# A change to a kernel

A Trainium2 kernel in raw Bass. Each change is traced through the code before it is run; then its result is given, and at the end why.

## The inputs

From the reference program:

~~~python
kernel_name = 'mk_decoder_postln_d2_seqx_r4_93d3ae'
~~~

The reference program's inputs, by name, type and shape:

~~~text
x: float32 [4, 512, 256]
ctx_1024: float32 [4, 512, 256]
mask_BxSxS2_bk1: bool [4, 512, 512]
L0_attn_fwd_in_proj_w: float32 [1024, 256]
L0_attn_fwd_conv_w: float32 [512, 4]
L0_attn_fwd_conv_b: float32 [512]
L0_attn_fwd_x_proj_w: float32 [48, 512]
L0_attn_fwd_dt_proj_w: float32 [512, 16]
L0_attn_fwd_dt_proj_b: float32 [512]
L0_attn_fwd_A_log: float32 [512, 16]
L0_attn_fwd_D: float32 [512]
L0_attn_fwd_out_proj_w: float32 [256, 512]
L0_attn_bwd_in_proj_w: float32 [1024, 256]
L0_attn_bwd_conv_w: float32 [512, 4]
L0_attn_bwd_conv_b: float32 [512]
L0_attn_bwd_x_proj_w: float32 [48, 512]
L0_attn_bwd_dt_proj_w: float32 [512, 16]
L0_attn_bwd_dt_proj_b: float32 [512]
L0_attn_bwd_A_log: float32 [512, 16]
L0_attn_bwd_D: float32 [512]
L0_attn_bwd_out_proj_w: float32 [256, 512]
L0_attn_ln_gamma: float32 [256]
L0_attn_ln_beta: float32 [256]
L0_xattn_w_q: float32 [16, 256, 64]
L0_xattn_w_k: float32 [16, 256, 64]
L0_xattn_w_v: float32 [16, 256, 64]
L0_xattn_w_o: float32 [1024, 256]
L0_xattn_b_o: float32 [256]
L0_xattn_gamma: float32 [256]
L0_xattn_beta: float32 [256]
L0_ffn_shared_up: float32 [1, 256, 1024]
L0_ffn_shared_down: float32 [1, 1024, 256]
L0_ffn_routed_up: float32 [8, 256, 1024]
L0_ffn_routed_down: float32 [8, 1024, 256]
L0_ffn_router_w: float32 [256, 8]
L1_attn_Wq: float32 [256, 256]
L1_attn_bq: float32 [256]
L1_attn_Wk: float32 [256, 256]
L1_attn_bk: float32 [256]
L1_attn_Wv: float32 [256, 256]
L1_attn_bv: float32 [256]
L1_attn_Wo: float32 [256, 256]
L1_attn_bo: float32 [256]
L1_attn_Wq_lsr: float32 [16, 16, 32]
L1_attn_Wk_lsr: float32 [16, 16, 32]
L1_xattn_W_Q: float32 [16, 256, 16]
L1_xattn_W_K: float32 [16, 256, 16]
L1_xattn_W_V: float32 [16, 256, 16]
L1_xattn_g_w: float32 [256, 256]
L1_xattn_g_b: float32 [256]
L1_xattn_out_w: float32 [256, 256]
L1_xattn_out_b: float32 [256]
L1_ffn_t_emb: float32 [4, 256]
L1_ffn_sw1: float32 [256, 512]
L1_ffn_sb1: float32 [512]
L1_ffn_sw3: float32 [256, 512]
L1_ffn_sb3: float32 [512]
L1_ffn_sw2: float32 [512, 256]
L1_ffn_sb2: float32 [256]
L1_ffn_w1: float32 [8, 256, 256]
L1_ffn_b1: float32 [8, 256]
L1_ffn_w2: float32 [8, 256, 256]
L1_ffn_b2: float32 [8, 256]
~~~

## The kernel

This version passes the check below. Parts that the changes do not touch are left out, as marked.

~~~python
from contextlib import ExitStack
import concourse.bass as bass
import numpy as np
from concourse import mybir
F32 = mybir.dt.float32
U8 = mybir.dt.uint8
ALU = mybir.AluOpType
ACT = mybir.ActivationFunctionType
AX_X = mybir.AxisListType.X
P = 128
NB, L, D = 4, 512, 256
TOK = NB * L
NT = TOK // P
LT = L // P
KD = D // P
DI, NS, DTR = 512, 16, 16
NJ = DI // P
DBL = DTR + 2 * NS
TILES = 39
def mamba_stage(nc, d, yo_dram, bc_dram):
    with ExitStack() as ctx:
        sb = lambda name, shape, dt=F32: ctx.enter_context(nc.sbuf_tensor("m_" + name, shape, dt))
        ps = lambda name, shape: ctx.enter_context(nc.psum_tensor("m_" + name, shape, F32))
        sem = lambda name: nc.alloc_semaphore("m_" + name)
# ... lines 25 to 31 left out
        xT = sb("xT", [P, KD, L])
# ... lines 33 to 36 left out
        ident = sb("ident", [P, P])
# ... lines 38 to 55 left out
        x_loaded = sem("x_loaded")
# ... lines 57 to 82 left out
        numbers = {}
# ... lines 84 to 111 left out
        with nc.Block() as block:
# ... lines 113 to 176 left out
            def _(pe):
# ... lines 178 to 224 left out
                def state_sum(i, q):
                    n, (j, s) = QN * i + q, divmod(q, NG)
                    bank = psy[:, (NJ * i + j) % 2, :]
# ... lines 228 to 266 left out
            def _(act):
# ... lines 268 to 313 left out
                def decay(i, q):
# ... lines 315 to 321 left out
                    for e in range(NP):
                        ins = act.activation(da[:, n % 2, e, at:at + L - 1], dt[:, u, j, at:at + L - 1], ACT.Exp,
# ... lines 324 to 437 left out
def norm_stage(nc, name, x, xT, ident_dram, first=None, out=None):
    with ExitStack() as ctx:
        sb = lambda n, shape, dt=F32: ctx.enter_context(nc.sbuf_tensor(name + n, shape, dt))
        used = []
        def sem(n):
            used.append(nc.alloc_semaphore(name + n))
            return used[-1]
        ident = sb("ident", [P, P])
        eps = sb("eps", [P, 1])
# ... lines 447 to 449 left out
        if first:
            yo = sb("yo", [P, NT, D])
            gb = sb("gb", [P, 2, D])
        psT = ctx.enter_context(nc.psum_tensor(name + "psT", [P, 2, KD, L], F32))
        loaded = sem("loaded")
# ... lines 455 to 464 left out
        with nc.Block() as block:
            @block.sync
            def _(sp):
                sp.dma_start(ident[:], ident_dram).then_inc(loaded, 16)
                if first:
                    sp.dma_start(yo[:], first["yo"].rearrange("(t p) c -> p t c", p=P)).then_inc(loaded, 16)
                    sp.dma_start(x[:], first["x"].rearrange("(t p) c -> p t c", p=P)).then_inc(loaded, 16)
                    sp.dma_start(gb[:], first["gb"].partition_broadcast(P)).then_inc(loaded, 16)
                if out is not None:
                    rows = out.rearrange("(b t p) c -> b p t c", p=P, t=LT)
                    for b in range(NB):
                        sp.wait_ge(normed, LT * (b + 1))
                        sp.dma_start(rows[b], x[:, LT * b:LT * (b + 1), :]).then_inc(stored, 16)
                    sp.wait_ge(stored, 16 * NB)
            @block.gpsimd
            def _(pool):
                pool.memset(eps[:], 1e-5).then_inc(eps_ready, 1)
            @block.vector
            def _(dve):
                dve.wait_ge(loaded, 16 * LOADS)
                steps = [0]
                def link(ins):
                    steps[0] += 1
                    ins.then_inc(step, 1)
                    dve.wait_ge(step, steps[0])
                def norm(rows, n, last):
                    for t in range(LT):
                        link(dve.bn_stats(stat[:, t, :], rows[:, t, :]))
                        ins = dve.bn_aggr(mv[:, n % 2, t, :], stat[:, t, :])
                    ins.then_inc(var_ready, 1)
                    dve.wait_ge(std_ready, n + 1)
                    link(dve.reciprocal(rstd[:, n % 2, :], rstd[:, n % 2, :]))
                    for t in range(LT):
                        ins = dve.tensor_scalar(rows[:, t, :], rows[:, t, :], mv[:, n % 2, t, 0:1],
                                                rstd[:, n % 2, t:t + 1], ALU.subtract, ALU.mult)
                        if last:
                            ins.then_inc(normed, 1)
# ... lines 502 to 512 left out
            def copy_out(act, b):
                for k in range(KD):
                    act.wait_ge(turned, KD * b + k + 1)
                    act.copy(xT[:, k, b * L:(b + 1) * L], psT[:, b % 2, k, :]).then_inc(copied, 1)
            @block.scalar
            def _(act):
                act.wait_ge(eps_ready, 1)
                for b in range(NB):
                    for r in range(ROUNDS):
                        n = ROUNDS * b + r
                        act.wait_ge(var_ready, n + 1)
                        act.activation(rstd[:, n % 2, :], mv[:, n % 2, :, 1], ACT.Sqrt, bias=eps[:]).then_inc(std_ready, 1)
# ... lines 525 to 528 left out
            if out is None:
                @block.tensor
                def _(pe):
                    pe.wait_ge(loaded, 16 * LOADS)
                    for b in range(NB):
                        pe.wait_ge(normed, LT * (b + 1))
                        if b >= 2:
                            pe.wait_ge(copied, KD * (b - 1))
                        for k in range(KD):
                            for t in range(LT):
                                mm = pe.transpose(psT[:, b % 2, k, t * P:(t + 1) * P],
                                                  x[:, LT * b + t, k * P:(k + 1) * P], ident[:])
# ... lines 541 to 547 stand in the diff
    TOTAL = NB * UNITS
    with ExitStack() as ctx:
        sb = lambda name, shape, dt=F32: ctx.enter_context(nc.sbuf_tensor("c_" + name, shape, dt))
        ps = lambda name, shape: ctx.enter_context(nc.psum_tensor("c_" + name, shape, F32))
        used = []
        def sem(name):
            used.append(nc.alloc_semaphore("c_" + name))
            return used[-1]
        ident = sb("ident", [P, P])
        wq = sb("wq", [P, KD, NH * HD])
        wk = sb("wk", [P, KD, NH * HD])
        wv = sb("wv", [P, KD, NH * HD])
        wo = sb("wo", [P, NM, D])
        rows = sb("rows", [P, 3, D])
        blank = sb("blank", [P, 1, D])
# ... lines 563 to 569 stand in the diff
        pr = sb("pr", [P, 3, 2, L])
        pT = sb("pT", [P, 2, 2, LT, L])
        oT = sb("oT", [P, NM, L])
        mx = sb("mx", [P, 2, 2])
        nmx = sb("nmx", [P, 3, 2])
        spare = sb("spare", [P, 4])
        total = sb("total", [P, 4, 2])
        share = sb("share", [P, 4, 2])
# ... lines 578 to 589 stand in the diff
        blanked = sem("blanked")
        bias_ready = sem("bias_ready")
        first_full = sem("first_full")
        first_act = sem("first_act")
        first_dve = sem("first_dve")
        s_full = sem("s_full")
        s_read = sem("s_read")
# ... lines 597 to 603 left out
        o_kept = sem("o_kept")
        x_full = sem("x_full")
        x_free = sem("x_free")
        res_ready = sem("res_ready")
        step = sem("step")
# ... lines 609 to 620 stand in the diff
        for n in range(TOTAL + 8):
            b, u = divmod(n, UNITS)
            if 1 <= b < NB and u in BEHIND:
# ... lines 624 to 646 stand in the diff
                            .then_inc(ctx_loaded[(b + 1) % 2], 16)
                        sp.wait_ge(bias_ready, b + 1)
                        sp.dma_start(mask[:], d["mask"].rearrange("b (t p) k -> b p t k", p=P)[b + 1]).then_inc(mask_loaded, 16)
                    if b >= 1:
                        sp.wait_ge(added, b)
# ... lines 652 to 659 stand in the diff
                def scale(n):
                    pool.wait_ge(share_ready, n + 1)
                    for i in range(2):
                        s = pr[:, n % 3, i, :]
                        pool.tensor_scalar(s, s, share[:, n % 4, i:i + 1], None, ALU.mult).then_inc(p_scaled, 1)
                for n in range(TOTAL):
                    scale(n)
                    if n % UNITS == 24:
                        pool.wait_ge(res_loaded, 16 * (n // UNITS) + 16)
                        if n < UNITS:
# ... lines 670 to 673 left out
            def _(pe):
                def project(out, b, what, m):
                    src = ctxT[:, b % 2]
                    for k in range(KD):
                        if what == "k":
                            w, r = wk[:, k, m * P:(m + 1) * P], src[:, k, :]
                        elif what == "q":
                            w, r = wq[:, k, m * P:(m + 1) * P], xT[:, k, b * L:(b + 1) * L]
                        else:
                            w, r = src[:, k, m % LT * P:(m % LT + 1) * P], wv[:, k, m // LT * L:(m // LT + 1) * L]
                        mm = pe.matmul(out, w, r, start=(k == 0), stop=(k == KD - 1))
                    return mm
# ... lines 686 to 694 stand in the diff
                    m, t = divmod(u, LT)
                    if n >= 2:
                        pe.wait_ge(s_read, 2 * (n - 1))
                    for i in range(2):
                        at = HD * i
                        mm = pe.matmul(psS[:, 2 * (n % 2) + i, :], qT[at:at + HD, m, t * P:(t + 1) * P], kT[at:at + HD, m, :],
                                       start=True, stop=True)
                    mm.then_inc(s_full, 1)
                def turn(n):
                    for i in range(2):
# ... lines 705 to 707 left out
                        for k in range(LT):
                            mm = pe.transpose(psT[:, i, k * P:(k + 1) * P], pr[:, n % 3, i, k * P:(k + 1) * P], ident[:])
                        mm.then_inc(t_full[i], 1)
                def attend(p, k):
# ... lines 712 to 715 left out
                            pe.wait_ge(o_kept, p)
                    m = p % NM
                    for i in range(2):
                        mm = pe.matmul(psO[HD * i:HD * (i + 1), :], v[:, k, (2 * m + i) * HD:(2 * m + i + 1) * HD],
# ... lines 720 to 731 stand in the diff
                            pe.wait_ge(loaded[2], 32)
                        for m in range(NM):
                            mm = pe.matmul(psX[:, 0:D], oT[:, m, t * P:(t + 1) * P], wo[:, m, :],
                                           start=(m == 0), stop=(m == NM - 1))
                    elif u in BEHIND and b >= 1:
                        mm = project(psX[:], b, *BEHIND[u])
                    else:
                        pe.wait_ge(ctx_loaded[(b + 1) % 2], 16 * ((b + 1) // 2 + 1))
                        mm = project(psX[:], b + 1, *AHEAD[u])
                    mm.then_inc(x_full, 1)
                def needed(n):
# ... lines 743 to 757 stand in the diff
                for n in range(TOTAL + 8):
                    b, u = divmod(n, UNITS)
                    if n + 2 < TOTAL:
                        needed(n + 2)
# ... lines 762 to 764 left out
                    if LT <= n < TOTAL + LT:
                        p = n // LT - 1
                        if p >= NM and p % NM in (0, 4) and n % LT == 0:
                            pe.wait_ge(x_free, numbers[p // NM * UNITS + (19 if p % NM else -5)] + 1)
# ... lines 769 to 774 stand in the diff
                if what == "q":
                    return copy(qT[:, m, :], out, HD ** -0.5)
                return copy(v[:, m % LT, m // LT * L:(m // LT + 1) * L], out, 1.0)
            @block.scalar
            def _(act):
                copy = lambda dst, src, scale: act.activation(dst, src, ACT.Copy, scale=scale)
# ... lines 781 to 788 left out
                def keep_turned(n):
# ... lines 790 to 793 left out
                    act.copy(pT[:, p % 2, 1, :, t * P:(t + 1) * P], psT[:, 1, :].rearrange("p (k q) -> p k q", q=P))\
                        .then_inc(t_kept[1], 1)
                def keep_out(p):
                    act.wait_ge(attended, p + 1)
                    if p >= NM and p % NM == 0:
                        act.wait_ge(x_full, numbers[p // NM * UNITS + 7] + 1)
                    act.copy(oT[:, p % NM, :], psO[:]).then_inc(o_kept, 1)
                def root(b):
                    act.wait_ge(var_ready, b + 1)
                    act.activation(std[:], mv[:, :, 1], ACT.Sqrt, scale=D / (D - 1)).then_inc(std_ready, 1)
                def keep_extra(n):
# ... lines 805 to 818 stand in the diff
                    b, u = divmod(n, UNITS)
                    if n < TOTAL:
                        keep_turned(n)
                    if n + 2 < TOTAL:
                        softmax(n + 2)
                    if LT <= n < TOTAL + LT and n % LT == LT - 1:
# ... lines 825 to 842 stand in the diff
                    if u == 0:
                        dve.wait_ge(bias_ready, b + 1)
                    if n >= 3:
                        dve.wait_ge(t_full[1], n - 2)
# ... lines 847 to 853 stand in the diff
                def invert(n):
                    dve.wait_ge(p_ready, 2 * n + 2)
                    if n >= 4:
                        dve.wait_ge(p_scaled, 2 * (n - 3))
                    dve.reciprocal(share[:, n % 4, :], total[:, n % 4, :]).then_inc(share_ready, 1)
                def keep_turned(n):
# ... lines 860 to 863 left out
                    dve.tensor_copy(pT[:, p % 2, 0, :, t * P:(t + 1) * P], psT[:, 0, :].rearrange("p (k q) -> p k q", q=P))\
                        .then_inc(t_kept[0], 1)
                def keep_extra(n):
                    b, u = divmod(n, UNITS)
                    if b >= 1 and u in OUT:
                        t = OUT[u]
                        dve.wait_ge(x_full, numbers[n] + 1)
                        if t == 0:
# ... lines 872 to 877 stand in the diff
                    if use[0] == "q" or use[0] == "v" and use[1] % 2 == 1:
                        dve.wait_ge(x_full, numbers[n] + 1)
                        keep_proj(dve, copy, psX[:], to, *use).then_inc(x_free, 1)
                steps = [0]
                def link(ins):
                    steps[0] += 1
                    ins.then_inc(step, 1)
                    dve.wait_ge(step, steps[0])
                def statistics(b):
                    for t in range(LT):
                        link(dve.bn_stats(stat[:, t, :], res[:, t, :]))
                    dve.memset(spare[:, 2:3], 0.0)
                    for t in range(LT):
                        ins = dve.bn_aggr(mv[:, t, :], stat[:, t, :])
                    ins.then_inc(var_ready, 1)
                def normalise(b):
                    dve.wait_ge(std_ready, b + 1)
                    link(dve.tensor_scalar(std[:], std[:], 1e-3, None, ALU.add))
                    link(dve.reciprocal(std[:], std[:]))
                    for t in range(LT):
                        link(dve.tensor_scalar(res[:, t, :], res[:, t, :], mv[:, t, 0:1], std[:, t:t + 1],
                                               ALU.subtract, ALU.mult))
                def scale(b):
                    link(dve.tensor_tensor(res[:], res[:], rows[:, 1:2, :].broadcast_to([P, LT, D]), ALU.mult))
                def shift(b):
                    link(dve.tensor_tensor(res[:], res[:], rows[:, 2:3, :].broadcast_to([P, LT, D]), ALU.add))
                def add_to_x(b):
# ... lines 905 to 913 stand in the diff
                row_max(1)
                invert(0)
# ... lines 916 to 921 stand in the diff
                    if n < TOTAL:
# ... lines 923 to 933 stand in the diff
def moe_stage(nc, d, x, xT, xs_dram, y_dram):
    NR, F = 8, 1024
    NF = F // P
    NC = 2 * NT
    CH = NT // 2
    with ExitStack() as ctx:
        sb = lambda name, shape, dt=F32: ctx.enter_context(nc.sbuf_tensor("e_" + name, shape, dt))
        ps = lambda name, shape: ctx.enter_context(nc.psum_tensor("e_" + name, shape, F32))
        used = []
        def sem(name):
            used.append(nc.alloc_semaphore("e_" + name))
            return used[-1]
        ident = sb("ident", [P, P])
        before = sb("before", [P, 2, P])
# ... lines 948 to 984 left out
        loaded = sem("loaded")
# ... lines 986 to 1011 left out
        with nc.Block() as block:
            @block.sync
            def _(sp):
                for dst, name in ((rw, "rw"), (before, "before"), (ident, "ident")):
                    sp.dma_start(dst[:], d[name]).then_inc(loaded, 16)
                sp.dma_start(marks[:, 0:NR + NR * NC + 2 * NR + TILES], d["marks"].partition_broadcast(P)).then_inc(loaded, 16)
# ... lines 1018 to 1025 left out
                for i in range(TILES + 1):
                    if i < TILES:
                        if i >= 4:
                            sp.wait_ge(xs_full, i - 3)
                        sp.dma_start(xs[:, i % 4], xs_dram[i * P:(i + 1) * P, :]).then_inc(xs_loaded[i % 4], 16)
# ... lines 1031 to 1056 left out
            def _(pe):
# ... lines 1058 to 1097 left out
                def turn_x(i):
                    pe.wait_ge(xs_loaded[i % 4], 16 * (i // 4 + 1))
                    if i == 0:
                        pe.wait_ge(added, CH)
                    else:
                        pe.wait_ge(xsT_ready, i)
                    for k in range(KD):
                        mm = pe.transpose(psE[:, 3, k * P:(k + 1) * P], xs[:, i % 4, k * P:(k + 1) * P], ident[:])
                    mm.then_inc(xs_full, 1)
# ... lines 1107 to 1168 left out
                def link(ins):
                    count[0] += 1
                    ins.then_inc(step, 1)
                    dve.wait_ge(step, count[0])
# ... lines 1173 to 1257 left out
def causal_attention_stage(nc, d, x, xT):
    NH, HD, RANK, SLOT = 16, 16, 32, 32
    NG, QH = 4, 4
    NM = NH // QH
    UNITS = NH // 2 * LT
    TOTAL = NB * UNITS
    with ExitStack() as ctx:
        sb = lambda name, shape, dt=F32: ctx.enter_context(nc.sbuf_tensor("a_" + name, shape, dt))
        ps = lambda name, shape: ctx.enter_context(nc.psum_tensor("a_" + name, shape, F32))
        sem = lambda name: nc.alloc_semaphore("a_" + name)
        ident = sb("ident", [P, P])
# ... lines 1269 to 1272 left out
        rows = sb("rows", [P, 2, D])
# ... lines 1274 to 1278 left out
        pr = sb("pr", [P, 3, 2, L])
# ... lines 1280 to 1285 left out
        psS = ps("psS", [P, 4, L])
        psT = ps("psT", [P, 2, L])
        psO = ps("psO", [P, L])
        psX = ps("psX", [P, L])
        loaded = sem("loaded")
# ... lines 1291 to 1300 left out
        x_full = sem("x_full")
        x_free = sem("x_free")
# ... lines 1303 to 1306 left out
        PROJ = [("qk", 0), ("qk", 2), ("qkl", 0), ("qkl", NM), ("v", 0), ("v", 1), ("qkl", 1), ("qkl", NM + 1),
# ... lines 1308 to 1313 left out
        numbers = {}
# ... lines 1315 to 1331 left out
        with nc.Block() as block:
# ... lines 1333 to 1346 left out
            def _(pe):
                pe.wait_ge(loaded, 16 * LOADS)
                def project(b, i, number):
                    pe.wait_ge(x_free, number)
                    what, m = PROJ[i]
# ... lines 1352 to 1378 left out
                def turn(n):
                    pe.wait_ge(p_ready, 2 * (n + 1))
                    first, last = item(n)
# ... lines 1382 to 1580 left out
def retention_stage(nc, d, x, xT):
    NH, HD, PAD = 16, 16, 32
    HM = P // PAD
    NM = NH // HM
    with ExitStack() as ctx:
        sb = lambda name, shape, dt=F32: ctx.enter_context(nc.sbuf_tensor("r_" + name, shape, dt))
        ps = lambda name, shape: ctx.enter_context(nc.psum_tensor("r_" + name, shape, F32))
        used = []
        def sem(name):
            used.append(nc.alloc_semaphore("r_" + name))
            return used[-1]
        ident = sb("ident", [P, P])
        w = {n: sb(n, [P, KD, D]) for n in ("rv", "rk", "rq", "rg", "ro")}
        rows = sb("rows", [P, 2, D])
# ... lines 1595 to 1598 left out
        eps = sb("eps", [P, 1])
        cb = sb("cb", [P, 2, KD, L])
        v = sb("v", [P, 2, LT, NH, PAD])
        part = sb("part", [P, 2, 2, 2, D])
# ... lines 1603 to 1617 left out
        psS = ps("psS", [P, 4, L])
        psO = ps("psO", [P, L])
        psC = ps("psC", [P, L])
        loaded = [sem(f"loaded{n}") for n in range(2)]
# ... lines 1622 to 1684 left out
        with nc.Block() as block:
# ... lines 1686 to 1709 left out
            def _(pe):
# ... lines 1711 to 1743 left out
                def turn(b, n):
                    a, m = divmod(n, NM)
                    bank, full = s_bank("turn", b, n)
# ... lines 1747 to 1785 left out
                def pick_out(b, m):
                    bank = c_bank("pick", b, m)
# ... lines 1788 to 1804 left out
                def turn_r(b):
                    pe.wait_ge(r_ready, b + 1)
                    for k in range(KD):
                        bank, full = s_bank("r", b, k)
# ... lines 1809 to 1811 left out
                def out_proj(b):
                    pe.wait_ge(rT_ready, KD * (b + 1))
                    for g in range(2):
                        bank = c_bank("out", b, g)
# ... lines 1816 to 1820 left out
                def turn_x(b):
                    pe.wait_ge(normed, b + 1)
                    for k in range(KD):
                        bank, full = s_bank("x", b, k)
                        for t in range(LT):
                            mm = pe.transpose(bank[:, t * P:(t + 1) * P], x[:, b * LT + t, k * P:(k + 1) * P], ident[:])
                        mm.then_inc(full, 1)
# ... lines 1828 to 1839 left out
            def _(act):
                def from_s(*key):
                    bank, use = s_no[key]
# ... lines 1843 to 1932 left out
            def _(dve):
                steps = [0]
                def link(ins):
                    steps[0] += 1
                    ins.then_inc(step, 1)
                    dve.wait_ge(step, steps[0])
                two = lambda a: a.rearrange("p (t c) -> p t c", t=2)
                pair = lambda y, e: y.rearrange("p t (i e) -> p t i e", e=2)[:, :, :, e]
                def rotate(b, n):
# ... lines 1942 to 1954 left out
                    for t in range(2):
                        ins = dve.tensor_tensor(pad[:, a, 2 * g + t, :, 0:HD],
# ... lines 1957 to 1974 left out
                def causal(b, m, i):
                    bank, use = s_no["sim", b, m, i]
# ... lines 1977 to 1986 left out
                def statistics(b):
# ... lines 1988 to 1990 left out
                    for t in range(LT):
                        ins = dve.bn_aggr(mv[:, t, :], stat[:, t, :])
                    ins.then_inc(mv_ready, 1)
                def normalise(b):
# ... lines 1995 to 1997 left out
                    for t in range(LT):
                        ins = dve.tensor_scalar(xs[:, t, :], xs[:, t, :], mv[:, t, 0:1], rstd[:, t:t + 1], ALU.subtract, ALU.mult)
# ... lines 2000 to 2049 left out
def hashed_moe_stage(nc, d, x, xT, x_dram, out):
    NC, HS, HR = 8, 512, 256
# ... lines 2052 to 2054 left out
    with ExitStack() as ctx:
        sb = lambda name, shape, dt=F32: ctx.enter_context(nc.sbuf_tensor("h_" + name, shape, dt))
        ps = lambda name, shape: ctx.enter_context(nc.psum_tensor("h_" + name, shape, F32))
        sem = lambda name: nc.alloc_semaphore("h_" + name)
# ... lines 2059 to 2064 left out
        rows = sb("rows", [P, 1 + NC, D])
        shift = sb("shift", [P, NC, D])
        eps = sb("eps", [P, 1])
# ... lines 2068 to 2078 left out
        x_loaded = sem("x_loaded")
# ... lines 2080 to 2099 left out
        with nc.Block() as block:
# ... lines 2101 to 2116 left out
            def _(pool):
                pool.memset(eps[:], 1e-5).then_inc(filled, 1)
                pool.wait_ge(rows_loaded, 16)
                for r in range(NC):
                    pool.tensor_tensor(shift[:, r], rows[:, 1 + EXPERTS[r][0]], rows[:, 1 + EXPERTS[r][1]], ALU.add).then_inc(mixed, 1)
                pool.tensor_scalar(rows[:, 0], rows[:, 0], 2.0, None, ALU.mult).then_inc(mixed, 1)
                pool.wait_ge(mixed, NC + 1)
                pool.tensor_tensor(shift[:], shift[:], rows[:, 0:1].broadcast_to([P, NC, D]), ALU.add).then_inc(mixed, 1)
                pool.wait_ge(mixed, NC + 2)
                pool.tensor_scalar(shift[:], shift[:], 0.25, None, ALU.mult).then_inc(mixed, 1)
                pool.wait_ge(mixed, NC + 3)
                pool.wait_ge(x_loaded, 16 * NC)
                for r in range(NC):
                    pool.tensor_tensor(xr[:, r], xr[:, r], shift[:, r:r + 1].broadcast_to([P, 2, D]), ALU.add).then_inc(shifted, 1)
# ... lines 2131 to 2133 left out
            def _(pe):
# ... lines 2135 to 2157 left out
                def down(r):
# ... lines 2159 to 2164 left out
                    for g in range(2):
                        tok = slice(g * P, (g + 1) * P)
                        bank = psD[:, 2 * (r % 2) + g]
# ... lines 2168 to 2180 left out
            def _(act):
                act.wait_ge(w_loaded[0], 48)
                for r in range(NC):
# ... lines 2184 to 2191 left out
                    for e in range(2):
                        act.wait_ge(up_full, r * UPS + MS + e + 1)
                        for m in range(MR):
                            at = 2 * MS + EXPERTS[r][e] * MR + m
                            act.activation(hr[:, r % 2, e, m, :], up_bank(r, MS + e)[:, m, :], ACT.Gelu,
                                           bias=cols[:, at:at + 1]).then_inc(hr_ready, 1)
                act.wait_ge(filled, 1)
                act.wait_ge(var_ready, 2 * NC)
                act.activation(rstd[:], mv[:, :, 1], ACT.Sqrt, bias=eps[:]).then_inc(std_ready, 1)
            @block.vector
            def _(dve):
                dve.wait_ge(w_loaded[0], 48)
                def gated(r):
                    if r >= 2:
                        dve.wait_ge(down_full, 2 * (r - 1))
                    for m in range(MS):
                        dve.wait_ge(silu_ready, r * MS + m + 1)
                        dve.scalar_tensor_tensor(hs[:, r % 2, m, :], up_bank(r, m)[:, 1, :], cols[:, MS + m:MS + m + 1],
                                                 act1[:, m % 2, :], ALU.add, ALU.mult).then_inc(hs_ready, 1)
                def add(r):
                    dve.wait_ge(shifted, r + 1)
                    for g in range(2):
                        dve.wait_ge(down_full, 2 * r + g + 1)
                        bank = psD[:, 2 * (r % 2) + g]
# ... lines 2216 to 2220 left out
                    for g in range(2):
                        dve.wait_ge(summed, 2 * r + g + 1)
                        dve.bn_stats(stat[:, 2 * r + g, :], xr[:, r, g, :]).then_inc(stats, 1)
                    for g in range(2):
                        dve.wait_ge(stats, 2 * r + g + 1)
                        dve.bn_aggr(mv[:, 2 * r + g, :], stat[:, 2 * r + g, :]).then_inc(var_ready, 1)
# ... lines 2227 to 2232 left out
                dve.reciprocal(rstd[:], rstd[:]).then_inc(inverted, 1)
                dve.wait_ge(inverted, 1)
                for n in range(2 * NC):
                    dve.tensor_scalar(xr[:, n // 2, n % 2, :], xr[:, n // 2, n % 2, :], mv[:, n, 0:1], rstd[:, n:n + 1],
                                      ALU.subtract, ALU.mult).then_inc(normed, 1)
def decoder_kernel(nc, d, out):
    dram = lambda name, shape: nc.dram_tensor(name, shape, F32, kind="Internal").ap()
    yo_dram = dram("yo_dram", [TOK, D])
    bc_dram = dram("bc_dram", [NB, 2, 2 * NS, L])
    x_dram = dram("x_dram", [TOK, D])
    xs_dram = dram("xs_dram", [TILES * P, D])
# ... lines 2244 to 2252 stand in the diff
        norm_stage(nc, "n4", x, xT, d["ident"])
        retention_stage(nc, d, x, xT)
        hashed_moe_stage(nc, d, x, xT, x_dram, out)
def k_tiles(w):
    return np.ascontiguousarray(w.reshape(-1, P, w.shape[-1]).transpose(1, 0, 2))
# ... lines 2258 to 2295 left out
def laid_out(i):
# ... lines 2297 to 2302 left out
    rows = lambda *names: np.stack([i[n] for n in names])
# ... lines 2304 to 2348 left out
~~~

## The check

Each version is built for the chip and then run in the instruction-level simulator with its race detector on. The run must end, and the outputs must be finite and agree with the reference within bounds. A version can fail by a data race, a semaphore race, a deadlock, NaN or inf, wrong values, a read of memory that it has not written, or a refusal by the build. The simulator fills memory that was never written with NaN and refuses most reads of bytes that still belong to an earlier tile. The race detector takes semaphore waits and drains, with what follows from them, as order. Queue order serves between TensorE's matmuls and transposes, except in the row-tile case below; on another engine it does not order a compute instruction's write after an earlier compute instruction's read, whatever the distance. It also counts as data races, when nothing orders them, two engines on one PSUM bank and 32-partition quadrant, reads included; two matmuls from different row tiles of one tiling mode into one bank and quadrant; and two Pool instructions in which different Q7 cores both read or both write the same 16 partitions, the cores being counted from each operand's start partition. A wait on an engine's compute instruction covers its earlier compute instructions. Most reads of SBUF or PSUM bytes last written under another tensor's name are refused, padding included.

## Change 1, to the kernel above

~~~diff
--- before.py
+++ after.py
@@ -541,7 +541,7 @@
                             mm.then_inc(turned, 1)
         nc.clear_and_free_semaphores(used)
         nc.all_engine_barrier()
-def cross_attention_stage(nc, d, x, xT, xs_dram):
+def cross_attention_stage(nc, d, x, xT, xs_dram, yo_dram):
     NH, HD = 16, 64
     NM = NH * HD // P
     UNITS = NM * LT
@@ -563,7 +563,7 @@
         ctxT = sb("ctxT", [P, 2, KD, L])
         res = sb("res", [P, LT, D])
         mask = sb("mask", [P, LT, L], U8)
-        bias = sb("bias", [P, 2, LT, L])
+        bias = sb("bias", [P, LT, L])
         kT = sb("kT", [P, NM, L])
         qT = sb("qT", [P, NM, L])
         v = sb("v", [P, LT, NH * HD])
@@ -578,12 +578,19 @@
         stat = sb("stat", [P, LT, 6])
         mv = sb("mv", [P, LT, 2])
         std = sb("std", [P, LT])
+        yo = sb("yo", [P, LT, D])
+        gb = sb("gb", [P, 2, D])
+        eps = sb("eps", [P, 1])
+        n_stat = sb("n_stat", [P, LT, 6])
+        n_mv = sb("n_mv", [P, LT, 2])
+        n_std = sb("n_std", [P, LT])
         psS = ps("psS", [P, 4, L])
         psT = ps("psT", [P, 2, L])
         psO = ps("psO", [P, L])
         psX = ps("psX", [P, L])
         loaded = [sem(f"loaded{n}") for n in range(3)]
         ctx_loaded = [sem(f"ctx_loaded{s}") for s in range(2)]
+        v_loaded = sem("v_loaded")
         res_loaded = sem("res_loaded")
         mask_loaded = sem("mask_loaded")
         blank_ready = sem("blank_ready")
@@ -609,12 +616,24 @@
         var_ready = sem("var_ready")
         std_ready = sem("std_ready")
         added = sem("added")
+        yo_loaded = sem("yo_loaded")
+        x_loaded = sem("x_loaded")
+        gb_loaded = sem("gb_loaded")
+        yo_added = sem("yo_added")
+        n_var = sem("n_var")
+        n_root = sem("n_root")
+        before_ready = sem("before_ready")
+        behind_ready = sem("behind_ready")
+        edge_full = sem("edge_full")
+        edge_kept = sem("edge_kept")
         MASKED = -1e30
-        FIRST = [("k", 0), ("q", 0), ("k", 1), ("q", 1), ("v", 0), ("v", 1), ("v", 2), ("v", 3), ("k", 2), ("q", 2),
-                 ("k", 3), ("q", 3), ("k", 4), ("q", 4), ("v", 4), ("v", 5), ("v", 6), ("v", 7), ("k", 5), ("q", 5),
-                 ("k", 6), ("q", 6), ("k", 7), ("q", 7)]
-        AHEAD = {4 * m + 8 + s: (what, m) for m in range(6) for s, what in enumerate("kq")}
+        FIRST = [("k", m) for m in range(NM)] + [("v", m) for m in range(NM)] + [("q", m) for m in range(NM)]
+        NKV = 2 * NM
+        AHEAD = {8: ("k", 0), 9: ("k", 1), 12: ("q", 0), 13: ("q", 1)}
+        AHEAD.update({4 * m + 8 + s: (what, m) for m in range(2, 6) for s, what in enumerate("kq")})
         AHEAD.update({22: ("v", 0), 23: ("v", 1), 26: ("v", 2), 27: ("v", 3)})
+        BEFORE = {10: 0, 11: 1}
+        AFTER = {30: 0, 31: 1}
         BEHIND = {0: ("k", 6), 1: ("q", 6), 2: ("k", 7), 3: ("q", 7), 14: ("v", 4), 15: ("v", 5), 18: ("v", 6), 19: ("v", 7)}
         OUT = {4: 0, 5: 1, 6: 2, 7: 3}
         numbers = {}
@@ -624,23 +643,49 @@
                 numbers[n] = len(numbers)
             elif b >= 1 and u in OUT:
                 numbers[n] = len(numbers)
-            elif b + 1 < NB and u in AHEAD:
+            elif b + 1 < NB and (u in AHEAD or u in BEFORE):
                 numbers[n] = len(numbers)
+            elif 1 <= b < NB and u in AFTER:
+                numbers[n] = len(numbers)
+        norm_no = {}
+        for use in [("yo", 0), ("x", 0)]:
+            norm_no[use] = len(norm_no)
+        for b in range(NB):
+            if b + 1 < NB:
+                for what in ("yo", "x"):
+                    norm_no[what, b + 1] = len(norm_no)
+            if b >= 1:
+                norm_no["next", b - 1] = len(norm_no)
+        norm_no["next", NB - 1] = len(norm_no)
+        def on_act(i):
+            return i < NKV or i % 2 == 0
+        def kept_by_act(i):
+            return sum(on_act(n) for n in range(i + 1))
+        def kept_by_dve(i):
+            return i + 1 - kept_by_act(i)
         with nc.Block() as block:
             @block.sync
             def _(sp):
+                rows_of = lambda a: a.rearrange("(b t p) c -> b p t c", p=P, t=LT)
+                sp.dma_start(yo[:], rows_of(yo_dram)[0]).then_inc(yo_loaded, 16)
                 sp.dma_start(ctxT[:, 0], d["ctxT"][:, :, 0:L]).then_inc(ctx_loaded[0], 16)
                 sp.dma_start(wk[:], d["wk"]).then_inc(loaded[0], 16)
-                sp.dma_start(wq[:], d["wq"]).then_inc(loaded[0], 16)
-                sp.dma_start(wv[:], d["wv"]).then_inc(loaded[0], 16)
+                sp.dma_start(gb[:], d["gb"].partition_broadcast(P)).then_inc(gb_loaded, 16)
+                sp.dma_start(x[:, 0:LT, :], rows_of(d["x"])[0]).then_inc(x_loaded, 16)
+                sp.dma_start(wv[:], d["wv"]).then_inc(v_loaded, 16)
+                sp.dma_start(ident[:], d["ident"]).then_inc(loaded[1], 16)
+                sp.dma_start(wq[:], d["wq"]).then_inc(loaded[1], 16)
                 sp.dma_start(mask[:], d["mask"].rearrange("b (t p) k -> b p t k", p=P)[0]).then_inc(mask_loaded, 16)
-                sp.dma_start(ident[:], d["ident"]).then_inc(loaded[1], 16)
+                for b in range(1, NB):
+                    sp.dma_start(x[:, b * LT:(b + 1) * LT, :], rows_of(d["x"])[b]).then_inc(x_loaded, 16)
                 sp.dma_start(rows[:], d["rows"].partition_broadcast(P)).then_inc(loaded[2], 16)
                 sp.dma_start(wo[:], d["wo"]).then_inc(loaded[2], 16)
                 for b in range(NB):
                     if b + 1 < NB:
+                        sp.wait_ge(yo_added, b + 1)
+                        sp.dma_start(yo[:], rows_of(yo_dram)[b + 1]).then_inc(yo_loaded, 16)
                         if b == 1:
-                            sp.wait_ge(first_full, len(FIRST))
+                            sp.wait_ge(first_full, NKV)
                         elif b >= 2:
                             sp.wait_ge(x_full, numbers[UNITS * (b - 1) + 19] + 1)
                         sp.dma_start(ctxT[:, (b + 1) % 2], d["ctxT"][:, :, (b + 1) * L:(b + 2) * L])\
@@ -652,8 +697,9 @@
                     sp.dma_start(res[:], d["ctx"].rearrange("(b t p) c -> b p t c", p=P, t=LT)[b]).then_inc(res_loaded, 16)
             @block.gpsimd
             def _(pool):
+                pool.memset(eps[:], 1e-5).then_inc(blank_ready, 1)
                 pool.memset(blank[:], 0.0).then_inc(blank_ready, 1)
-                pool.wait_ge(blank_ready, 1)
+                pool.wait_ge(blank_ready, 2)
                 pool.dma_start(xs_dram.rearrange("(i p) c -> p i c", p=P), blank[:].broadcast_to([P, TILES, D]))\
                     .then_inc(blanked, 16)
                 pool.wait_ge(loaded[2], 32)
@@ -686,9 +732,15 @@
                 def first(i):
                     if i == 0:
                         pe.wait_ge(ctx_loaded[0], 16)
-                        pe.wait_ge(loaded[0], 48)
+                        pe.wait_ge(loaded[0], 16)
+                    if i == NM:
+                        pe.wait_ge(v_loaded, 16)
+                    if i == NKV:
+                        pe.wait_ge(edge_kept, KD)
                     if i >= 4:
-                        pe.wait_ge((first_act, first_dve)[i % 2], i // 2 - 1)
+                        pe.wait_ge(first_act, kept_by_act(i - 4))
+                    if i >= 4 and kept_by_dve(i - 4):
+                        pe.wait_ge(first_dve, kept_by_dve(i - 4))
                     project(psS[:, i % 4, :], 0, *FIRST[i]).then_inc(first_full, 1)
                 def scores(n):
                     b, u = divmod(n, UNITS)
@@ -720,12 +772,22 @@
                                        pT[:, p % 2, i, k, :], start=(k == 0), stop=(k == LT - 1), skip_group_check=True)
                     if k == LT - 1:
                         mm.then_inc(attended, 1)
+                def turn_x(bank, b, k):
+                    for t in range(LT):
+                        mm = pe.transpose(bank[:, t * P:(t + 1) * P], x[:, b * LT + t, k * P:(k + 1) * P], ident[:])
+                    return mm
                 def extra(n):
                     b, u = divmod(n, UNITS)
                     r = numbers[n]
                     if r >= 1:
                         pe.wait_ge(x_free, r)
-                    if b >= 1 and u in OUT:
+                    if b + 1 < NB and u in BEFORE:
+                        pe.wait_ge(before_ready, b + 2)
+                        mm = turn_x(psX, b + 1, BEFORE[u])
+                    elif b >= 1 and u in AFTER:
+                        pe.wait_ge(behind_ready, b)
+                        mm = turn_x(psX, b - 1, AFTER[u])
+                    elif b >= 1 and u in OUT:
                         t = OUT[u]
                         if t == 0:
                             pe.wait_ge(o_kept, NM * b)
@@ -743,15 +805,20 @@
                     b, u = divmod(n, UNITS)
                     if b == 0:
                         if n == 0:
-                            pe.wait_ge(first_act, len(FIRST) // 2)
-                            pe.wait_ge(first_dve, len(FIRST) // 2)
+                            pe.wait_ge(first_act, kept_by_act(len(FIRST) - 1))
+                            pe.wait_ge(first_dve, kept_by_dve(len(FIRST) - 1))
                     elif u % LT == 0:
                         m = u // LT
-                        made = UNITS * (b - 1) + 4 * m + 9 if m < 6 else UNITS * b + 2 * (m - 6) + 1
+                        made = UNITS * (b - 1) + (12 + m if m < 2 else 4 * m + 9) if m < 6 else UNITS * b + 2 * (m - 6) + 1
                         pe.wait_ge(x_free, numbers[made] + 1)
-                for i in range(len(FIRST)):
+                for i in range(NKV):
                     first(i)
-                pe.wait_ge(loaded[1], 16)
+                pe.wait_ge(loaded[1], 32)
+                pe.wait_ge(before_ready, 1)
+                for k in range(KD):
+                    turn_x(psT[:, k, :], 0, k).then_inc(edge_full, 1)
+                for i in range(NKV, len(FIRST)):
+                    first(i)
                 for n in range(2):
                     needed(n)
                     scores(n)
@@ -769,6 +836,9 @@
                         attend(p, n % LT)
                     if n in numbers:
                         extra(n)
+                pe.wait_ge(behind_ready, NB)
+                for k in range(KD):
+                    turn_x(psT[:, k, :], NB - 1, k).then_inc(edge_full, 1)
             def keep_proj(eng, copy, out, b, what, m):
                 if what == "k":
                     return copy(kT[:, m, :], out, 1.0)
@@ -805,14 +875,36 @@
                     b, u = divmod(n, UNITS)
                     if b >= 1 and u in OUT:
                         return
+                    if u in BEFORE or u in AFTER:
+                        to, k = (b + 1, BEFORE[u]) if u in BEFORE else (b - 1, AFTER[u])
+                        act.wait_ge(x_full, numbers[n] + 1)
+                        act.copy(xT[:, k, to * L:(to + 1) * L], psX[:]).then_inc(x_free, 1)
+                        return
                     use = BEHIND[u] if b >= 1 and u in BEHIND else AHEAD[u]
                     to = b if b >= 1 and u in BEHIND else b + 1
                     if use[0] == "k" or use[0] == "v" and use[1] % 2 == 0:
                         act.wait_ge(x_full, numbers[n] + 1)
                         keep_proj(act, copy, psX[:], to, *use).then_inc(x_free, 1)
-                for i in range(0, len(FIRST), 2):
+                def norm_root(*use):
+                    act.wait_ge(n_var, norm_no[use] + 1)
+                    act.activation(n_std[:], n_mv[:, :, 1], ACT.Sqrt, bias=eps[:]).then_inc(n_root, 1)
+                def keep_edge(b, n):
+                    for k in range(KD):
+                        act.wait_ge(edge_full, KD * n + k + 1)
+                        act.copy(xT[:, k, b * L:(b + 1) * L], psT[:, k, :]).then_inc(edge_kept, 1)
+                def keep_first(i):
                     act.wait_ge(first_full, i + 1)
                     keep_proj(act, copy, psS[:, i % 4, :], 0, *FIRST[i]).then_inc(first_act, 1)
+                act.wait_ge(blank_ready, 2)
+                norm_root("yo", 0)
+                for i in range(4):
+                    keep_first(i)
+                norm_root("x", 0)
+                for i in range(4, NKV):
+                    keep_first(i)
+                keep_edge(0, 0)
+                for i in range(NKV, len(FIRST), 2):
+                    keep_first(i)
                 softmax(0)
                 softmax(1)
                 for n in range(TOTAL + 8):
@@ -825,18 +917,25 @@
                         keep_out(n // LT - 1)
                     if n in numbers:
                         keep_extra(n)
+                    if b + 1 < NB and u == 1:
+                        norm_root("yo", b + 1)
+                    if b + 1 < NB and u == 7:
+                        norm_root("x", b + 1)
                     if b >= 1 and u == 9:
                         root(b - 1)
+                    if 1 <= b < NB and u == 21:
+                        norm_root("next", b - 1)
                 root(NB - 1)
+                norm_root("next", NB - 1)
+                keep_edge(NB - 1, 1)
             @block.vector
             def _(dve):
-                dve.wait_ge(loaded[2], 32)
                 copy = lambda dst, src, scale: dve.tensor_scalar(dst, src, scale, None, ALU.mult)
                 def make_bias(b):
                     dve.wait_ge(mask_loaded, 16 * b + 16)
-                    if b >= 2:
-                        dve.wait_ge(s_read, 2 * UNITS * (b - 1))
-                    dve.tensor_scalar(bias[:, b % 2], mask[:], MASKED, None, ALU.mult).then_inc(bias_ready, 1)
+                    if b >= 1:
+                        dve.wait_ge(s_read, 2 * UNITS * b)
+                    dve.tensor_scalar(bias[:], mask[:], MASKED, None, ALU.mult).then_inc(bias_ready, 1)
                 def row_max(n):
                     b, u = divmod(n, UNITS)
                     t = u % LT
@@ -847,7 +946,7 @@
                     dve.wait_ge(s_full, n + 1)
                     for i in range(2):
                         dve.memset(spare[:, i:i + 1], 0.0)
-                        dve.tensor_tensor_reduce(pr[:, n % 3, i, :], psS[:, 2 * (n % 2) + i, :], bias[:, b % 2, t, :], 1.0, -3e38,
+                        dve.tensor_tensor_reduce(pr[:, n % 3, i, :], psS[:, 2 * (n % 2) + i, :], bias[:, t, :], 1.0, -3e38,
                                                  ALU.add, ALU.max, mx[:, n % 2, i:i + 1]).then_inc(s_read, 1)
                     dve.wait_ge(s_read, 2 * n + 2)
                     dve.tensor_scalar(nmx[:, n % 3, :], mx[:, n % 2, :], -1.0, None, ALU.mult).then_inc(max_ready, 1)
@@ -872,6 +971,8 @@
                             dve.wait_ge(res_ready, b)
                         link(dve.tensor_tensor(res[:, t, :], res[:, t, :], psX[:, 0:D], ALU.add))
                         dve.nop().then_inc(x_free, 1)
+                        return
+                    if u in BEFORE or u in AFTER:
                         return
                     use = BEHIND[u] if b >= 1 and u in BEHIND else AHEAD[u]
                     to = b if b >= 1 and u in BEHIND else b + 1
@@ -905,9 +1006,54 @@
                     xs = x[:, LT * b:LT * (b + 1), :]
                     link(dve.tensor_tensor(xs, xs, res[:], ALU.add))
                     dve.nop().then_inc(added, 1)
+                def norm_stats(rows, *use):
+                    for t in range(LT):
+                        link(dve.bn_stats(n_stat[:, t, :], rows[:, t, :]))
+                    for t in range(LT):
+                        ins = dve.bn_aggr(n_mv[:, t, :], n_stat[:, t, :])
+                    ins.then_inc(n_var, 1)
+                def norm_apply(rows, done, *use):
+                    dve.wait_ge(n_root, norm_no[use] + 1)
+                    link(dve.reciprocal(n_std[:], n_std[:]))
+                    for t in range(LT):
+                        link(dve.tensor_scalar(rows[:, t, :], rows[:, t, :], n_mv[:, t, 0:1], n_std[:, t:t + 1],
+                                               ALU.subtract, ALU.mult))
+                    if done:
+                        dve.nop().then_inc(done, 1)
+                batch = lambda b: x[:, LT * b:LT * (b + 1), :]
+                def yo_stats(b):
+                    dve.wait_ge(yo_loaded, 16 * (b + 1))
+                    norm_stats(yo, "yo", b)
+                def yo_apply(b):
+                    norm_apply(yo, None, "yo", b)
+                def yo_scale(b):
+                    dve.wait_ge(gb_loaded, 16)
+                    link(dve.tensor_tensor(yo[:], yo[:], gb[:, 0:1, :].broadcast_to([P, LT, D]), ALU.mult))
+                def yo_shift(b):
+                    link(dve.tensor_tensor(yo[:], yo[:], gb[:, 1:2, :].broadcast_to([P, LT, D]), ALU.add))
+                def yo_add(b):
+                    if b == 0:
+                        dve.wait_ge(x_loaded, 16)
+                    else:
+                        dve.wait_ge(x_loaded, 16 * NB)
+                    link(dve.tensor_tensor(batch(b), batch(b), yo[:], ALU.add))
+                    dve.nop().then_inc(yo_added, 1)
+                def x_stats(b):
+                    norm_stats(batch(b), "x", b)
+                def x_apply(b):
+                    norm_apply(batch(b), before_ready, "x", b)
+                def next_stats(b):
+                    norm_stats(batch(b), "next", b)
+                def next_apply(b):
+                    norm_apply(batch(b), behind_ready, "next", b)
+                before_parts = {0: yo_stats, 2: yo_apply, 3: yo_scale, 4: yo_shift, 5: yo_add, 6: x_stats, 9: x_apply}
+                behind_parts = {19: next_stats, 23: next_apply}
                 norm_parts = {8: statistics, 11: normalise, 13: scale, 15: shift, 17: add_to_x}
+                for part in before_parts.values():
+                    part(0)
+                dve.wait_ge(loaded[2], 32)
                 make_bias(0)
-                for i in range(1, len(FIRST), 2):
+                for i in range(NKV + 1, len(FIRST), 2):
                     dve.wait_ge(first_full, i + 1)
                     keep_proj(dve, copy, psS[:, i % 4, :], 0, *FIRST[i]).then_inc(first_dve, 1)
                 row_max(0)
@@ -916,6 +1062,8 @@
                 for n in range(TOTAL + 8):
                     b, u = divmod(n, UNITS)
                     if n + 2 < TOTAL:
+                        if (n + 2) % UNITS == 0:
+                            make_bias((n + 2) // UNITS)
                         row_max(n + 2)
                     if n + 1 < TOTAL:
                         invert(n + 1)
@@ -923,11 +1071,15 @@
                         keep_turned(n)
                     if n in numbers:
                         keep_extra(n)
+                    if b + 1 < NB and u in before_parts:
+                        before_parts[u](b + 1)
                     if b >= 1 and u in norm_parts and n < TOTAL:
                         norm_parts[u](b - 1)
-                    if u == 12 and b + 1 < NB:
-                        make_bias(b + 1)
+                    if 1 <= b < NB and u in behind_parts:
+                        behind_parts[u](b - 1)
                 for part in norm_parts.values():
+                    part(NB - 1)
+                for part in behind_parts.values():
                     part(NB - 1)
         nc.clear_and_free_semaphores(used)
         nc.all_engine_barrier()
@@ -2244,9 +2396,7 @@
     y_dram = dram("y_dram", [TILES * P, D])
     mamba_stage(nc, d, yo_dram, bc_dram)
     with nc.sbuf_tensor("x_rows", [P, NT, D], F32) as x, nc.sbuf_tensor("x_cols", [P, KD, TOK], F32) as xT:
-        norm_stage(nc, "n1", x, xT, d["ident"], first=dict(yo=yo_dram, x=d["x"], gb=d["gb"]))
-        cross_attention_stage(nc, d, x, xT, xs_dram)
-        norm_stage(nc, "n2", x, xT, d["ident"])
+        cross_attention_stage(nc, d, x, xT, xs_dram, yo_dram)
         moe_stage(nc, d, x, xT, xs_dram, y_dram)
         norm_stage(nc, "n3", x, xT, d["ident"])
         causal_attention_stage(nc, d, x, xT)
~~~

### Trace

1. Hunks in order.
   - Signature gains `yo_dram`.
   - `bias` shrinks from [P,2,LT,L] to [P,LT,L]. New SBUF: `yo`, `gb`, `eps`, `n_stat`, `n_mv`, `n_std`.
   - New semaphores: `v_loaded`, `yo_loaded`, `x_loaded`, `gb_loaded`, `yo_added`, `n_var`, `n_root`, `before_ready`, `behind_ready`, `edge_full`, `edge_kept`.
   - `FIRST` becomes 8 k, 8 v, 8 q. `AHEAD` moves its first four uses. `BEFORE` (units 10, 11) and `AFTER` (30, 31) are new, as is `norm_no`.
   - SP: loads reordered, x in four DMAs, yo per batch. Pool: `eps` memset.
   - PE: new waits in `first`, new `turn_x`, an edge through psT at start and end.
   - ACT: `norm_root`, `keep_edge`, `keep_first`. DVE: norm parts, `make_bias` moved.
   - Caller: both norm stages, n1 and n2, go.

2. Space, by partition: x and xT 32768; ident 512; four weights 32768; rows 3072; blank 1024; ctxT 8192; res 4096; mask 2048; bias 8192; kT, qT, v 49152; pr 12288; pT 32768; oT 16384; yo 4096; gb 2048; about 412 of small tensors. The sum is 209820 bytes, against about 212,800 usable. The version before needed about 1900 more. It fits, barring padding of a few hundred bytes.

3. Single `bias`. `make_bias(b)` runs at n+2 = 32b, after `row_max(32b-1)`, and waits `s_read` for 64b, which is two increments for each of 32b units. `row_max` at u == 0 then waits `bias_ready` b+1. The mask for b+1 is loaded after `bias_ready` b+1. Both directions are closed by waits.

4. The FIRST run. `first(0)` waits `loaded[0]` 16 (wk alone) and ctx. `first(8)` waits `v_loaded`. For i = 16: `kept_by_act(12)` = 13 and `kept_by_dve(12)` = 0, so no DVE wait. For i = 21: i-4 = 17 gives ACT 17, DVE 1. Totals at n = 0 are 20 and 4, matching ACT's 16 + 4 and DVE's odd 17..23. Bank i%4 is thus free each time. `loaded[1]` is now ident plus wq and is waited at its full 32.

5. Start edge: `turn_x(psT[:, k, :], 0, k)` follows `before_ready` 1. ACT copies into xT, and `first(16)` waits `edge_kept` 2. That orders both the q projections' read and the later write of psT by `turn(0)`.

6. Numbering. `norm_no`: yo0=0, x0=1, yo1=2, x1=3, yo2=4, x2=5, next0=6, yo3=7, x3=8, next1=9, next2=10, next3=11. ACT calls them at u = 1, 7, 21; DVE runs statistics at 0, 6, 19 and applies at 2, 9, 23. For block 1 the sequence is yo2, x2, next0 on both sides. Could `n_mv` be overwritten while ACT reads it? Each apply waits `n_root` before the next statistics, so no.

7. Deadlock over block b. PE at u = 10 waits `before_ready` b+2, given by DVE at u = 9, which needs ACT's root at u = 7, which needs DVE's u = 6. Each lies earlier in the loops. `yo_stats(b+1)` at u = 0 needs the load of SP's iteration b, behind `added` b-1 (block b-1, u = 17) and `yo_added` b+1 (block b-1, u = 5; for b = 0 the prologue). No cycle appears in the printed lines.

8. xT and x. `BEFORE` copies precede q0 at u = 12, whose `extra` waits `x_free` for all previous extras. `needed` takes 12+m for m < 2, where q0 and q1 now sit. `AFTER` rewrites xT of b-1 once its q6 and q7 were projected in block b-1, and ACT's `x_full` wait covers those matmuls. The end edge on psT follows `behind_ready` 4, which comes through `n_root` from an ACT that has already done its `keep_turned` calls. DVE's own reads precede too.

9. Pool and `eps`: two memsets raise `blank_ready`, and both Pool and ACT wait for 2. ACT's Sqrt with bias `eps[:]` and input `n_mv[:, :, 1]` is the form the old norm stage used. With n1 gone, ACT's copies write every xT batch before its read.

10. DMA semaphores. `yo_loaded` has one DMA in flight at a time, since `sp.wait_ge(yo_added, b + 1)` precedes the next. `gb_loaded` and `v_loaded` have one DMA each.

11. `x_loaded` differs. SP issues `sp.dma_start(x[:, 0:LT, :], ...).then_inc(x_loaded, 16)`, then wv, ident, wq, mask, then three more x loads with the same `.then_inc(x_loaded, 16)`. No SP wait stands between the first and those three. DVE in `yo_add(0)` does `dve.wait_ge(x_loaded, 16)`. Can other increments meet that 16? Four DMAs, 64 in all, may be in flight together.

12. The Trainium skill's DMA page says a DMA's 16 comes from engines that finish independently, and that when two DMAs in flight share a semaphore the early completions of the later one can fill the earlier one's count. Issue from one engine gives no completion order. So 16 can be met with parts of batch 0 missing.

13. Does something else keep the later three back? DVE reaches `yo_add(0)` after `yo_loaded` 16, ACT's root and `gb_loaded`; none of these says anything about x. SP reaches the three loads without any wait. Batches b >= 1 wait 16 * NB, which is unambiguous; only the b == 0 branch waits at a partial count. Elsewhere in this stage a partial count has one load outstanding, or separate semaphores as in `ctx_loaded[(b + 1) % 2]`.

14. Consequence: the wait does not establish that x[:, 0:LT, :] has landed. The next line, `tensor_tensor(batch(b), batch(b), yo[:], ALU.add)`, reads and writes it. The same flaw could be named a data race on x, but the ambiguous wait comes first.

15. Weighing. The other new accesses close. The `x_loaded` wait of 16 with four outstanding DMAs can be met by different increments, and it is met in the prologue before attention begins. The forecast is a semaphore race. What remains open is whether the detector takes the loads of one queue as finishing in order, for which no ground is seen.

Verdict before the run: it fails with a semaphore race (chance of passing: 20 in 100).

### Result

The version failed with a semaphore race.

~~~text
SemaphoreRace: DVE (I-10003) waits for semaphore $167 c_x_loaded >= 16, which can be met by SP (I-5525) (incremented it to 16) and also by SP (I-5532) (incremented it to 64): on hardware the wait may pass after either.
~~~

## Trying a fix

Steps 11 to 13 found this fault: semaphore $167 c_x_loaded >= 16 is the `b == 0` wait of DVE (I-10003); SP (I-5525) is likely the batch 0 load, and SP (I-5532) the last of four. A repair must give batch 0 its own semaphore.

~~~diff
--- before.py
+++ after.py
@@ -618,4 +618,5 @@
         added = sem("added")
         yo_loaded = sem("yo_loaded")
+        x_first = sem("x_first")
         x_loaded = sem("x_loaded")
         gb_loaded = sem("gb_loaded")
@@ -672,5 +673,5 @@
                 sp.dma_start(wk[:], d["wk"]).then_inc(loaded[0], 16)
                 sp.dma_start(gb[:], d["gb"].partition_broadcast(P)).then_inc(gb_loaded, 16)
-                sp.dma_start(x[:, 0:LT, :], rows_of(d["x"])[0]).then_inc(x_loaded, 16)
+                sp.dma_start(x[:, 0:LT, :], rows_of(d["x"])[0]).then_inc(x_first, 16)
                 sp.dma_start(wv[:], d["wv"]).then_inc(v_loaded, 16)
                 sp.dma_start(ident[:], d["ident"]).then_inc(loaded[1], 16)
@@ -1034,7 +1035,7 @@
                 def yo_add(b):
                     if b == 0:
-                        dve.wait_ge(x_loaded, 16)
+                        dve.wait_ge(x_first, 16)
                     else:
-                        dve.wait_ge(x_loaded, 16 * NB)
+                        dve.wait_ge(x_loaded, 16 * (NB - 1))
                     link(dve.tensor_tensor(batch(b), batch(b), yo[:], ALU.add))
                     dve.nop().then_inc(yo_added, 1)
~~~

`x_first` is raised by one DMA only, so 16 means that batch 0 has landed. The other three loads raise `x_loaded` to 48, and every wait on it asks for `16 * (NB - 1)`, the full 48. One more semaphore is taken, and `used` frees it; SBUF is unchanged. The later attention and norm ordering was not reached before the stop, so a hidden second fault is the main risk. Chance of passing: 80 in 100.

The patched version passed the check.

The pass shows that a count of its own for batch 0 removes the reported race, and that no second fault was hidden under this check; it says nothing of a chip, on which the patched version was not run. The try says that a repair must give batch 0 its own semaphore, which is too strict: a wait for the full 64 at `b == 0` would also close the race, but it would hold batch 0 back until all four loads had landed. The patch cures the fault. It gives up nothing of the change: the three later loads may still be in flight while batch 0 is added, and one more semaphore is taken. The printed lines show no other wait of this kind to mend.

## Why change 1 failed

The rule is on the Trainium skill's DMA page: the engines of a DMA finish independently, so when several DMAs are in flight on a semaphore with no wait between them, a wait on it below their full count does not show that any one of them has landed. Before the change `norm_stage` loaded x by one DMA and awaited `16 * LOADS`, whose constant is left out. A chip could be harmed too, since that page reports stale data on trn2 from such sharing.

The trace in hindsight. Steps 11 to 13 decided it and hold.

Step 8 is false in a detail: "once its q6 and q7 were projected in block b-1". For batch 0 (b = 1) `FIRST` projects them in the prologue; `BEHIND` does so only for `b >= 1`. The order still holds. Step 1 is loose too: of the first four uses of `AHEAD` only ("q", 0) and ("k", 1) change places, at units 9 and 12, while units 8 and 13 keep theirs.

Recounted and right: 209820 bytes, the `FIRST` counts 20 and 4, the `norm_no` list, 64 for `x_loaded`. Step 7 says itself that it covers printed lines only.

The doubt left in step 15 is settled: the detector does not take one queue's loads as finishing in order. The pass of the patched version supports the steps that found no other fault under the checker.

To carry over. When one load is split into several DMAs so that work can start on the first piece, check each wait below the full count: if later loads on the same semaphore may be in flight by then, give the first piece its own semaphore, wait for the full count, or hold the later loads back until that wait has passed. Of these, the first lets work on the first piece start while the later loads are in flight.
